# A change to a kernel

A Trainium2 kernel in Tile. Each change is traced through the code before it is run; then its result is given, and at the end why.

## The inputs

From the reference program:

~~~python
kernel_name = 'mk_macaron_d2_jaxref_r8_c251b0'
~~~

The reference program's inputs, by name, type and shape:

~~~text
L0_attn_hidden_states: float32 [4, 512, 128]
L0_attn_wq: float32 [128, 1024]
L0_attn_wk: float32 [128, 1024]
L0_attn_wv: float32 [128, 1024]
L0_attn_wo: float32 [1024, 128]
L0_attn_rel_emb: float32 [32, 16]
L0_ffn_W_r: float32 [128, 128]
L0_ffn_W_k: float32 [128, 128]
L0_ffn_W_v: float32 [128, 128]
L0_ffn_mu_r: float32 [128]
L0_ffn_mu_k: float32 [128]
L1_attn_Wz: float32 [128, 128]
L1_attn_bz: float32 [128]
L1_attn_Wh: float32 [128, 128]
L1_attn_bh: float32 [128]
L1_attn_gamma: float32 [128]
L1_attn_beta: float32 [128]
L1_ffn_wqkv: float32 [2, 128, 1536]
L1_ffn_q_scale: float32 [2, 64]
L1_ffn_k_scale: float32 [2, 64]
L1_ffn_wo: float32 [2, 512, 128]
L1_ffn_ln_g: float32 [2, 128]
L1_ffn_ln_b: float32 [2, 128]
L1_ffn_w1: float32 [2, 128, 682]
L1_ffn_b1: float32 [2, 682]
L1_ffn_w2: float32 [2, 341, 128]
L1_ffn_b2: float32 [2, 128]
~~~

## The kernel

This version passes the check below. Lines that stand in the diff are not repeated here, as marked.

~~~python
from contextlib import ExitStack
import concourse.bass as bass
import concourse.tile as tile
from concourse import mybir
from concourse._compat import with_exitstack
FP = mybir.dt.float32
AF = mybir.ActivationFunctionType
ALU = mybir.AluOpType
AX = mybir.AxisListType
PSUM = bass.MemoryType.PSUM
DRAM = bass.MemoryType.DRAM
P = 128
B, T, D = 4, 512, 128
NT = T // P
EPS = 1e-5
H0, DK = 16, 64
NB, MAXD = 32, 128
NPAIR0 = H0 // 2
NREL = 2 * T - 1
WW = 2 * T - P
DEPTH, H1, DH, WIN = 2, 8, 64, 64
INNER = H1 * DH
HID = 341
NHC = 3
KEYS = 2 * WIN
DX = DH + 1
QK_SCALE = 8.0
NEG = -1.0e30
BIG = 3.0e38
V_MUR, V_MUK, V_BZ, V_BH = 0, 1, 2, 3
V_LNG, V_LNB, V_B1A, V_B1G = 4, 6, 8, 14
V_B2, V_GAMMA, V_BETA = 20, 22, 23
NVEC = 24
R_QK = 0
NROW = R_QK + DEPTH * 2 * 2 * DH
@with_exitstack
def tile_macaron(ctx: ExitStack, tc: tile.TileContext, i: dict, out: bass.AP):
    nc = tc.nc
    const = ctx.enter_context(tc.tile_pool(name="const", bufs=1))
    psA = ctx.enter_context(tc.tile_pool(name="psA", bufs=2, space=PSUM))
    psS = ctx.enter_context(tc.tile_pool(name="psS", bufs=4, space=PSUM))
    small = ctx.enter_context(tc.tile_pool(name="small", bufs=4))
    dram = ctx.enter_context(tc.tile_pool(name="dram", bufs=1, space=DRAM))
    def cload(name, shape, src, eng=None):
# ... lines 45 to 53 stand in the diff
    w_k = cload("w_k", [D, D], i["L0_ffn_W_k"], nc.scalar)
# ... lines 55 to 189 stand in the diff
        xc = pool.tile([P, T], FP, tag="xc", name="xc")
        nc.vector.scalar_tensor_tensor(xc, pm, -1.0, src, ALU.mult, ALU.add)
        sq = pool.tile([P, T], FP, tag="hn", name="sqc")
        nc.scalar.activation(sq, xc, AF.Square)
# ... lines 194 to 202 stand in the diff
        return h, ((slice(0, 64), slice(0, T)), (slice(64, 128), slice(1, T + 1)))
    def local_layer(pool, lane, l, box):
        wqkv, wo, w1, w2 = wqkv_sb[l], wo1_sb[l], w1_sb[l], w2_sb[l]
        cs, sn = cos_sb[l], sin_sb[l]
        h = box[0]
        kT, va, vo = lane
        half = DH // 2
        qT = pool.tile([P, H1 // 2, T], FP, tag="qT", name="qT")
        oT = qT
        us, es = {}, {}
        def rotate(t):
            pq = psA.tile([P, 2, INNER], FP, tag="A", name="pq")
            for g in range(2):
                nc.tensor.matmul(
                    pq[:, g, :], lhsT=h[:, t * P : (t + 1) * P],
                    rhs=wqkv[:, g * INNER : (g + 1) * INNER], start=True, stop=True,
                )
            p4 = pq.rearrange("p g (h d) -> p g h d", d=DH)
            sq = pool.tile([P, 2 * INNER], FP, tag="w", name="sq", bufs=3)
            nc.scalar.activation(sq, pq.rearrange("p g c -> p (g c)"), AF.Square)
            u = pool.tile([P, 2 * INNER], FP, tag="u", name="u", bufs=3)
            w = pool.tile([P, 2 * INNER], FP, tag="w", name="w", bufs=3)
            u4 = u.rearrange("p (g h d) -> p g h d", g=2, d=DH)
            w4 = w.rearrange("p (g h d) -> p g h d", g=2, d=DH)
            ct = cs[:, t].unsqueeze(2).to_broadcast([P, 2, H1, DH])
            st = sn[:, t].unsqueeze(2).to_broadcast([P, 2, H1, DH])
            nc.vector.tensor_tensor(u4, p4, ct, ALU.mult)
            nc.vector.tensor_tensor(w4[..., :half], p4[..., half:], st[..., :half], ALU.mult)
# ... lines 231 to 239 stand in the diff
                u3, u3, rn.unsqueeze(2).to_broadcast([P, 2 * H1, DH]), ALU.mult
            )
            us[t] = u
        def values(t):
            pv = psS.tile([P, H1, DH], FP, tag="S", name="pv")
            nc.tensor.matmul(
                pv, lhsT=h[:, t * P : (t + 1) * P], rhs=wqkv[:, 2 * INNER :], start=True, stop=True
            )
            nc.scalar.copy(va[:, t, :, :DH], pv)
        def turn(t):
            u = us.pop(t)
            for g in range(2):
                ptp = psS.tile([P, H1 // 2, P], FP, tag="S", name="ptp")
                for pr in range(H1 // 2):
                    c = g * INNER + pr * P
                    nc.tensor.transpose(ptp[:, pr, :], u[:, c : c + P], ident)
                if g == 0:
                    nc.scalar.copy(qT[:, :, t * P : (t + 1) * P], ptp)
                else:
                    nc.scalar.copy(kT[:, :, WIN + t * P : WIN + (t + 1) * P], ptp)
        def soften(t):
            sc = psA.tile([P, 2, H1 // 2, KEYS], FP, tag="A", name="sc")
            for pr in range(H1 // 2):
                for blk in range(2):
                    q0 = t * P + blk * WIN
                    for j in range(2):
                        hp = slice(j * DH, (j + 1) * DH)
                        nc.tensor.matmul(
                            sc[blk * WIN : (blk + 1) * WIN, j, pr, :], lhsT=qT[hp, pr, q0 : q0 + WIN],
                            rhs=kT[hp, pr, q0 : q0 + KEYS], start=True, stop=True,
                        )
            e = pool.tile([P, H1, KEYS], FP, tag="e", name="e", bufs=3)
            mask = mask_sb[:, 0 if t == 0 else 1, :].unsqueeze(1).to_broadcast([P, H1, KEYS])
            nc.vector.tensor_tensor(e, sc.rearrange("p j r k -> p (j r) k"), mask, ALU.add)
            mx = small.tile([P, H1], FP, tag="mx", name="mx")
            nc.vector.tensor_reduce(mx, e, AX.X, ALU.max)
# ... lines 276 to 282 stand in the diff
            pT = pool.tile([P, H1, P], FP, tag="pT", name="pT")
            for j in range(2):
                ptp = psS.tile([P, H1 // 2, P], FP, tag="S", name="ptp")
                for pr in range(H1 // 2):
                    nc.tensor.transpose(ptp[:, pr, :], e[:, j * (H1 // 2) + pr, :], ident)
                nc.scalar.copy(pT[:, j * (H1 // 2) : (j + 1) * (H1 // 2), :], ptp)
            o = pool.tile([P, H1, DH], FP, tag="o", name="o")
            for r in range(2):
                po = psS.tile([P, H1 // 2, DX], FP, tag="S", name="po")
                for hh in range(H1 // 2):
                    hd = r * (H1 // 2) + hh
                    for blk in range(2):
                        nc.tensor.matmul(
                            po[blk * WIN : (blk + 1) * WIN, hh, :],
                            lhsT=pT[:, (hd % 2) * (H1 // 2) + hd // 2, blk * WIN : (blk + 1) * WIN],
                            rhs=(va if blk else vo)[:, t, hd, :], start=True, stop=True,
                        )
                rc = small.tile([P, H1 // 2, 1], FP, tag="rc", name="rc")
                nc.vector.reciprocal(rc, po[:, :, DH:])
                nc.vector.tensor_tensor(
                    o[:, r * (H1 // 2) : (r + 1) * (H1 // 2), :], po[:, :, :DH],
                    rc.to_broadcast([P, H1 // 2, DH]), ALU.mult,
                )
            of = o.rearrange("p h d -> p (h d)")
            ptp = psS.tile([P, H1 // 2, P], FP, tag="S", name="pto")
            for pr in range(H1 // 2):
                nc.tensor.transpose(ptp[:, pr, :], of[:, pr * P : (pr + 1) * P], ident)
            nc.scalar.copy(oT[:, :, t * P : (t + 1) * P], ptp)
        for t in range(NT):
            values(t)
            rotate(t)
            if t == NT - 1:
                nc.sync.dma_start(out=vo[64:128], in_=va[0:64])
                nc.sync.dma_start(out=vo[0:64, 1:], in_=va[64:128, : NT - 1])
            if t > 0:
                turn(t - 1)
                soften(t - 1)
            yield
        turn(NT - 1)
        soften(NT - 1)
        yield
        for t in range(NT):
            weigh(t)
            yield
        pj = psS.tile([P, T], FP, tag="S", name="pj")
        for pr in range(H1 // 2):
            nc.tensor.matmul(
                pj, lhsT=wo[:, pr, :], rhs=oT[:, pr, :], start=(pr == 0), stop=(pr == H1 // 2 - 1)
            )
        h2, parts = shifted(pool, "h2")
        for rows_, cols in parts:
            nc.vector.tensor_tensor(h2[rows_, cols], pj[rows_, :], h[rows_, cols], ALU.add)
        yield
        xc, rs = centred(pool, h2[:, :T])
        hn = pool.tile([P, T], FP, tag="hn", name="hn")
        nc.gpsimd.tensor_tensor(hn, xc, rs, ALU.mult)
        yield
        hid = pool.tile([P, NHC, T], FP, tag="hid", name="hid", bufs=1)
        for c in range(NHC):
            n = min(P, HID - c * P)
            pag = psA.tile([P, 2, T], FP, tag="A", name="pag")
            for g in range(2):
# ... lines 345 to 351 stand in the diff
        yield
        pf = psS.tile([P, T], FP, tag="S", name="pf")
        for c in range(NHC):
            n = min(P, HID - c * P)
            nc.tensor.matmul(
                pf, lhsT=w2[:n, c, :], rhs=hid[:n, c, :], start=(c == 0), stop=(c == NHC - 1)
            )
        h3, parts = shifted(pool, "h")
        for rows_, cols in parts:
            nc.vector.scalar_tensor_tensor(
                h3[rows_, cols], pf[rows_, :], vecs[rows_, V_B2 + l : V_B2 + l + 1], h2[rows_, cols],
                ALU.add, ALU.add,
            )
        box[0] = h3
        yield
    def local_stage(pool, lane, b):
        xT = xTs[b]
        xc, rs = centred(pool, xT)
        h, parts = shifted(pool, "h")
        for rows_, cols in parts:
            nc.gpsimd.tensor_tensor(h[rows_, cols], xc[rows_, :], rs[rows_, :], ALU.mult)
        yield
        box = [h]
        for l in range(DEPTH):
            yield from local_layer(pool, lane, l, box)
        for rows_, cols in parts:
            nc.vector.scalar_tensor_tensor(
                xT[rows_, :], box[0][rows_, cols], 0.5, xT[rows_, :], ALU.mult, ALU.add
            )
        yield
    def recurrence(pool, b):
        xT = xTs[b]
        xc, rs = centred(pool, xT)
        y = pool.tile([P, T], FP, tag="hn", name="y")
        nc.gpsimd.tensor_tensor(y, xc, rs, ALU.mult)
        pzh = psA.tile([P, 2, T], FP, tag="A", name="pzh")
# ... lines 388 to 398 stand in the diff
        nc.gpsimd.tensor_tensor(z, z, ra, ALU.mult)
        yield
        hT = pool.tile([P, T], FP, tag="ge", name="hT")
        nc.vector.tensor_tensor_scan(hT, co, z, 0.0, ALU.mult, ALU.add)
        nc.vector.scalar_tensor_tensor(xT, y, vec(V_BETA), xT, ALU.add, ALU.add)
        yield
        xc, rs = centred(pool, hT)
# ... lines 406 to 435 stand in the diff
            nc.scalar.dma_start(out=rel, in_=i["L0_attn_rel_emb"])
            onehot = rpool.tile([NB, NREL], FP, tag="onehot", name="onehot")
            nc.scalar.dma_start(out=onehot, in_=i["onehot"])
            trow = rpool.tile([H0, NREL], FP, tag="trow", name="trow")
            prel = psA.tile([P, 2, T], FP, tag="A", name="prel")
            nc.tensor.matmul(prel[:H0, 0, :], lhsT=rel, rhs=onehot[:, :T], start=True, stop=True)
            nc.tensor.matmul(prel[:H0, 1, : T - 1], lhsT=rel, rhs=onehot[:, T:], start=True, stop=True)
            nc.scalar.copy(trow[:, :T], prel[:H0, 0, :])
            nc.scalar.copy(trow[:, T:], prel[:H0, 1, : T - 1])
            nc.sync.dma_start(out=tdram, in_=trow)
        rows = l0w.tile([P, NROW], FP, tag="rows", name="rows")
        nc.scalar.dma_start(out=rows, in_=i["rows"].partition_broadcast(P))
        wqkv_sb, wo1_sb, w1_sb, w2_sb, cos_sb, sin_sb = [], [], [], [], [], []
        for l in range(DEPTH):
            wqkv_sb.append(cload(f"wqkv{l}", [D, 3 * INNER], i["L1_ffn_wqkv"][l]))
            wo1_sb.append(
                cload(f"wo{l}", [P, H1 // 2, D], i["L1_ffn_wo"][l].rearrange("(c p) d -> p c d", p=P))
            )
            w1_sb.append(cload(f"w1{l}", [D, 2 * HID], i["L1_ffn_w1"][l]))
            t = const.tile([P, NHC, D], FP, tag=f"w2{l}", name=f"w2{l}")
            nf = HID // P
            nc.sync.dma_start(
                out=t[:, :nf, :], in_=i["L1_ffn_w2"][l, : nf * P].rearrange("(c p) d -> p c d", p=P)
            )
            nc.sync.dma_start(out=t[: HID - nf * P, nf, :], in_=i["L1_ffn_w2"][l, nf * P :])
# ... lines 461 to 474 stand in the diff
            for tab, which in ((cos_sb[l], 0), (sin_sb[l], 1)):
                c0 = R_QK + (2 * l + which) * 2 * DH
                sc = rows[:, c0 : c0 + 2 * DH].unsqueeze(1).to_broadcast([P, NT, 2 * DH])
                tf = tab.rearrange("p n g d -> p n (g d)")
                nc.gpsimd.tensor_tensor(tf, tf, sc, ALU.mult)
        b1_sb = const.tile([P, DEPTH, 2, NHC], FP, tag="b1", name="b1")
        for l in range(DEPTH):
            pb = psS.tile([P, 2, NHC], FP, tag="S", name="pb")
            for g in range(2):
                for c in range(NHC):
                    n = min(P, HID - c * P)
                    c0 = g * HID + c * P
                    nc.tensor.matmul(
                        pb[:n, g, c : c + 1], lhsT=w1_sb[l][:, c0 : c0 + n], rhs=vec(V_LNB + l),
                        start=True, stop=True,
                    )
                    v0 = (V_B1G if g else V_B1A) + l * NHC + c
                    nc.vector.tensor_tensor(
# ... lines 493 to 525 stand in the diff
            nc.gpsimd.memset(kT[:, :, 0:WIN], 0.0)
            va = pool.tile([P, NT, H1, DX], FP, tag=f"va{n}", name="va", bufs=1)
            nc.gpsimd.memset(va[:, :, :, DH:], 1.0)
            vo = pool.tile([P, NT, H1, DX], FP, tag=f"vo{n}", name="vo", bufs=1)
            nc.gpsimd.memset(vo[0:64, 0], 0.0)
# ... lines 531 to 543 stand in the diff
    ident = np.eye(P, dtype=f4)
    flip = np.ascontiguousarray(ident[::-1])
    rel = np.arange(-(T - 1), T)
    far = np.abs(rel)
    start = np.array([8, 12, 16, 23, 32, 46, 64, 91])
    bucket = np.where(far < 8, far, 7 + (far[:, None] >= start).sum(1)) + np.where(rel > 0, NB // 2, 0)
    onehot = (np.arange(NB)[:, None] == bucket).astype(f4)
    p, c = np.arange(P)[:, None] % WIN, np.arange(KEYS)[None, :]
    seen = (c >= p) & (c <= p + WIN)
    first = seen & ((c >= WIN) | (np.arange(P)[:, None] >= WIN))
    mask = np.stack([first, seen], axis=1)
    mask = np.where(mask, f4(0.0), f4(NEG)).astype(f4)
    half = np.arange(0, DH, 2, dtype=f4)
    inv = (f4(1.0) / f4(10000.0) ** (half / f4(DH))).astype(f4)
    t = np.arange(T, dtype=f4)
    freqs = (t[:, None] * inv[None, :]).astype(f4).astype(np.float64)
    base = ((half + f4(0.4 * DH)) / f4(1.4 * DH)).astype(np.float64)
    scale = base[None, :] ** (((t - T // 2) / f4(WIN // 2)).astype(np.float64)[:, None])
    def table(a, signed):
        q, k = QK_SCALE * a * scale, a / scale
        both = np.stack([np.concatenate([-v if signed else v, v], axis=1) for v in (q, k)], axis=1)
        return np.ascontiguousarray(both.reshape(NT, P, 2, DH).transpose(1, 0, 2, 3).astype(f4))
    return {
        "ident": ident, "flip": flip, "onehot": onehot, "mask": mask,
        "cos": table(np.cos(freqs), False), "sin": table(np.sin(freqs), True),
    }
_WEIGHTS = [
    "L0_attn_wq", "L0_attn_wk", "L0_attn_wv", "L0_attn_wo", "L0_attn_rel_emb",
    "L1_attn_Wz", "L1_attn_Wh", "L1_ffn_wqkv", "L1_ffn_wo", "L1_ffn_w1", "L1_ffn_w2",
]
def _packed(inputs):
    import numpy as np
    vecs = np.zeros((P, NVEC), np.float32)
    vecs[:, V_MUR], vecs[:, V_MUK] = inputs["L0_ffn_mu_r"], inputs["L0_ffn_mu_k"]
    vecs[:, V_BZ], vecs[:, V_BH] = inputs["L1_attn_bz"], inputs["L1_attn_bh"]
    for l in range(DEPTH):
        vecs[:, V_B2 + l] = inputs["L1_ffn_b2"][l]
        vecs[:, V_LNG + l], vecs[:, V_LNB + l] = inputs["L1_ffn_ln_g"][l], inputs["L1_ffn_ln_b"][l]
        for c in range(NHC):
            n = min(P, HID - c * P)
            b1 = inputs["L1_ffn_b1"][l]
            vecs[:n, V_B1A + l * NHC + c] = b1[c * P : c * P + n]
            vecs[:n, V_B1G + l * NHC + c] = b1[HID + c * P : HID + c * P + n]
    vecs[:, V_GAMMA], vecs[:, V_BETA] = inputs["L1_attn_gamma"], inputs["L1_attn_beta"]
    parts = []
    for l in range(DEPTH):
        q, k = inputs["L1_ffn_q_scale"][l], inputs["L1_ffn_k_scale"][l]
        half = DH // 2
        parts += [q, k, q[half:], q[:half], k[half:], k[:half]]
    return {"vecs": vecs, "rows": np.concatenate(parts).astype(np.float32)}
def kernel(**inputs):
    import numpy as _np
    import concourse.bacc as _bacc
    import concourse.tile as _tile
    from concourse import mybir as _mybir
    from concourse.bass_utils import run_bass_kernel_spmd as _run
    inputs = {k: _np.asarray(v) for k, v in inputs.items()}
    sent = {"x": inputs["L0_attn_hidden_states"]}
    sent |= {k: inputs[k] for k in _WEIGHTS} | _packed(inputs) | _constants()
    sent |= {k: inputs[k].T for k in ("L0_ffn_W_r", "L0_ffn_W_k", "L0_ffn_W_v")}
    nc = _bacc.Bacc("TRN2", target_bir_lowering=False, num_devices=1)
    arrays, args = {}, {}
    for name, a in sent.items():
        a = _np.ascontiguousarray(a)
        arrays[f"in_{name}_dram"] = a
        args[name] = nc.dram_tensor(
            f"in_{name}_dram", a.shape, _mybir.dt.from_np(a.dtype), kind="ExternalInput"
        ).ap()
    out = nc.dram_tensor("out_0_dram", (B, T, D), FP, kind="ExternalOutput").ap()
    with _tile.TileContext(nc) as tc:
        tile_macaron(tc, args, out)
    r = _run(nc, [arrays], core_ids=[0])
    return r.results[0]["out_0_dram"]
~~~

## The check

Each version is built for the chip and then run in the instruction-level simulator with its race detector on. The run must end, and the outputs must be finite and agree with the reference within bounds. A version can fail by a data race, a semaphore race, a deadlock, NaN or inf, wrong values, a read of memory that it has not written, or a refusal by the build. The simulator fills memory that was never written with NaN and refuses most reads of bytes that still belong to an earlier tile. Tile gives a tile its slot at its first write; tiles of one tag take their slots in the order in which the code first writes them, while other ready work may be reordered; a deadlock over slots is found when the kernel is built.

## Change 1, to the kernel above

~~~diff
--- before.py
+++ after.py
@@ -45,9 +45,11 @@
         t = const.tile(shape, FP, tag=name, name=name)
         (eng or nc.sync).dma_start(out=t, in_=src)
         return t
-    x = const.tile([P, B, NT, D], FP, tag="x", name="x")
+    xin = ctx.enter_context(tc.tile_pool(name="xin", bufs=1))
+    xs = [xin.tile([P, NT, D], FP, tag=f"x{b}", name="x") for b in range(B)]
     for b in range(B):
-        nc.sync.dma_start(out=x[:, b], in_=i["x"][b].rearrange("(n p) d -> p n d", p=P))
+        nc.sync.dma_start(out=xs[b], in_=i["x"][b].rearrange("(n p) d -> p n d", p=P))
+    xTs = [const.tile([P, T], FP, tag=f"xT{b}", name="xT") for b in range(B)]
     ident = cload("ident", [P, P], i["ident"], nc.scalar)
     vecs = cload("vecs", [P, NVEC], i["vecs"], nc.scalar)
     w_r = cload("w_r", [D, D], i["L0_ffn_W_r"], nc.scalar)
@@ -55,135 +57,43 @@
     w_v = cload("w_v", [D, D], i["L0_ffn_W_v"], nc.scalar)
     eps = const.tile([P, 1], FP, tag="eps", name="eps")
     nc.gpsimd.memset(eps, EPS)
+    tiny = const.tile([P, 2], FP, tag="tiny", name="tiny")
+    nc.gpsimd.memset(tiny[:, 0:1], -1e-24)
+    nc.gpsimd.memset(tiny[:, 1:2], 1e-24)
+    ones_sb = const.tile([P, P], FP, tag="ones", name="ones")
+    nc.gpsimd.memset(ones_sb, 1.0 / D)
     def vec(col, n=P):
         return vecs[:n, col : col + 1]
-    def layernorm(src, dst):
-        st = small.tile([P, NT, nc.vector.BN_STATS_DIM], FP, tag="st", name="st")
-        mv = small.tile([P, NT, nc.vector.BN_AGGR_DIM], FP, tag="mv", name="mv")
-        for t in range(NT):
-            nc.vector.bn_stats(st[:, t, :], src[:, t, :])
-            nc.vector.bn_aggr(mv[:, t, :], st[:, t, :])
-        rstd = small.tile([P, NT], FP, tag="rstd", name="rstd")
-        nc.scalar.activation(rstd, mv[:, :, 1], AF.Sqrt, bias=eps)
-        nc.vector.reciprocal(rstd, rstd)
-        for t in range(NT):
-            nc.vector.tensor_scalar(
-                dst[:, t, :], src[:, t, :], mv[:, t, 0:1], rstd[:, t : t + 1], ALU.subtract, ALU.mult
-            )
-    def transposed(src):
-        pt = psS.tile([P, T], FP, tag="S", name="pt")
-        for t in range(NT):
-            nc.tensor.transpose(pt[:, t * P : (t + 1) * P], src[:, t, :], ident)
-        return pt
-    def rwkv(pool, b):
-        xb = x[:, b]
-        y = pool.tile([P, NT, D], FP, tag="y", name="y")
-        layernorm(xb, y)
-        pt = transposed(y)
-        yT = pool.tile([P, T + 1], FP, tag="yT", name="yT")
-        nc.gpsimd.memset(yT[:, 0:1], 0.0)
-        nc.scalar.copy(yT[:, 1:], pt)
-        diff = pool.tile([P, T], FP, tag="diff", name="diff")
-        nc.gpsimd.tensor_tensor(diff, yT[:, 1:], yT[:, :T], ALU.subtract)
-        xr = pool.tile([P, T], FP, tag="xr", name="xr")
-        nc.vector.scalar_tensor_tensor(xr, diff, vec(V_MUR), yT[:, :T], ALU.mult, ALU.add)
-        xk = pool.tile([P, T], FP, tag="xk", name="xk")
-        nc.vector.scalar_tensor_tensor(xk, diff, vec(V_MUK), yT[:, :T], ALU.mult, ALU.add)
-        pk = psS.tile([P, T], FP, tag="S", name="pk")
-        nc.tensor.matmul(pk, lhsT=w_k, rhs=xk, start=True, stop=True)
-        kr = pool.tile([P, T], FP, tag="kr", name="kr")
-        nc.scalar.activation(kr, pk, AF.Relu)
-        ka = pool.tile([P, T], FP, tag="ka", name="ka")
-        nc.gpsimd.tensor_tensor(ka, kr, kr, ALU.mult)
-        pr = psA.tile([P, 2, T], FP, tag="A", name="pr")
-        for t in range(NT):
-            s = slice(t * P, (t + 1) * P)
-            nc.tensor.matmul(pr[:, 0, s], lhsT=xr[:, s], rhs=w_r, start=True, stop=True)
-        for t in range(NT):
-            s = slice(t * P, (t + 1) * P)
-            nc.tensor.matmul(pr[:, 1, s], lhsT=ka[:, s], rhs=w_v, start=True, stop=True)
-        r = pool.tile([P, T], FP, tag="r", name="r")
-        nc.scalar.activation(r, pr[:, 0, :], AF.Sigmoid)
-        m = pool.tile([P, T], FP, tag="m", name="m")
-        nc.vector.tensor_tensor(m, pr[:, 1, :], r, ALU.mult)
-        xf = xb.rearrange("p n d -> p (n d)")
-        nc.vector.scalar_tensor_tensor(xf, m, 0.5, xf, ALU.mult, ALU.add)
-    def attention(pool, w, b, bias):
-        wq, wk, wv, wo = w
-        xb = x[:, b]
-        y = pool.tile([P, NT, D], FP, tag="y", name="y", bufs=1)
-        layernorm(xb, y)
-        pt = transposed(y)
-        yT = pool.tile([P, T], FP, tag="yT", name="yT")
-        nc.scalar.copy(yT, pt)
-        v = pool.tile([P, NT, H0 * DK], FP, tag="v", name="v", bufs=1)
-        for t in range(NT):
-            pv = psA.tile([P, 2, T], FP, tag="A", name="pv")
-            for g in range(2):
-                nc.tensor.matmul(
-                    pv[:, g, :], lhsT=yT[:, t * P : (t + 1) * P], rhs=wv[:, g * T : (g + 1) * T],
-                    start=True, stop=True,
-                )
-            nc.scalar.copy(v[:, t, :], pv.rearrange("p g c -> p (g c)"))
-        oT = pool.tile([P, NPAIR0, T], FP, tag="oT", name="oT", bufs=1)
-        for pr in range(NPAIR0):
-            c = slice(pr * P, (pr + 1) * P)
-            pqk = psA.tile([P, 2, T], FP, tag="A", name="pqk")
-            nc.tensor.matmul(pqk[:, 0, :], lhsT=wq[:, c], rhs=yT, start=True, stop=True)
-            nc.tensor.matmul(pqk[:, 1, :], lhsT=wk[:, c], rhs=yT, start=True, stop=True)
-            qkT = pool.tile([P, 2, T], FP, tag="qkT", name="qkT")
-            nc.vector.tensor_copy(qkT[:, 0, :], pqk[:, 0, :])
-            nc.scalar.copy(qkT[:, 1, :], pqk[:, 1, :])
-            pT = [pool.tile([P, NT, T], FP, tag="pT", name="pT", bufs=3) for _ in range(2)]
-            for q in range(NT):
-                sc = psA.tile([P, 2, T], FP, tag="A", name="sc")
-                for j in range(2):
-                    hp = slice(j * DK, (j + 1) * DK)
-                    nc.tensor.matmul(
-                        sc[:, j, :], lhsT=qkT[hp, 0, q * P : (q + 1) * P], rhs=qkT[hp, 1, :],
-                        start=True, stop=True,
+    class Tables:
+        EXP_LN, GELU, SIGMOID = 6, 10, 2
+        def __init__(self):
+            self.set, self.load, self.users = None, None, []
+        @staticmethod
+        def after(ins, earlier):
+            tc.add_manual_dep(
+                ins, earlier.name,
+                mybir.DependencyInfo(mybir.DependencyClass.NoSync, mybir.DependencyReason.DATA),
+                reason="table",
+            )
+        def activation(self, which, *args, **kw):
+            if which != self.set:
+                load = nc.scalar.add_instruction(
+                    mybir.InstLoadActFuncSet(
+                        name=nc.get_next_instruction_name(), engine=mybir.EngineType.Activation,
+                        act_func_set_id=which,
                     )
-                e = pool.tile([P, 2, T], FP, tag="e", name="e", bufs=3)
-                nmx = small.tile([P, 2], FP, tag="nmx", name="nmx")
-                sm = small.tile([P, 2], FP, tag="sm", name="sm")
-                off = T - P - q * P
-                for j in range(2):
-                    nc.vector.tensor_tensor_reduce(
-                        out=e[:, j, :], in0=sc[:, j, :], in1=bias[:, 2 * pr + j, off : off + T],
-                        scale=-1.0, scalar=BIG, op0=ALU.add, op1=ALU.min, accum_out=nmx[:, j : j + 1],
-                    )
-                    nc.scalar.activation(
-                        e[:, j, :], e[:, j, :], AF.Exp, bias=nmx[:, j : j + 1], scale=-1.0,
-                        accum_out=sm[:, j : j + 1],
-                    )
-                nc.vector.reciprocal(sm, sm)
-                nc.gpsimd.tensor_tensor(e, e, sm.unsqueeze(2).to_broadcast([P, 2, T]), ALU.mult)
-                for j in range(2):
-                    ptp = psS.tile([P, NT, P], FP, tag="S", name="ptp")
-                    for k in range(NT):
-                        nc.tensor.transpose(ptp[:, k, :], e[:, j, k * P : (k + 1) * P], ident)
-                    dst = pT[j][:, :, q * P : (q + 1) * P]
-                    if j == 0:
-                        nc.vector.tensor_copy(dst, ptp)
-                    else:
-                        nc.scalar.copy(dst, ptp)
-            po = psS.tile([P, T], FP, tag="S", name="po")
-            for j in range(2):
-                h = 2 * pr + j
-                for k in range(NT):
-                    nc.tensor.matmul(
-                        po[j * DK : (j + 1) * DK, :], lhsT=v[:, k, h * DK : (h + 1) * DK],
-                        rhs=pT[j][:, k, :], start=(k == 0), stop=(k == NT - 1),
-                    )
-            nc.vector.tensor_copy(oT[:, pr, :], po)
-        pj = psS.tile([P, NT, D], FP, tag="S", name="pj")
-        for t in range(NT):
-            for pr in range(NPAIR0):
-                nc.tensor.matmul(
-                    pj[:, t, :], lhsT=oT[:, pr, t * P : (t + 1) * P], rhs=wo[:, pr, :],
-                    start=(pr == 0), stop=(pr == NPAIR0 - 1),
-                )
-        nc.vector.tensor_tensor(xb, pj, xb, ALU.add)
+                ).ins
+                for u in self.users:
+                    self.after(load, u)
+                self.set, self.load, self.users = which, load, []
+            ins = nc.scalar.activation(*args, **kw).ins
+            self.after(ins, self.load)
+            self.users.append(ins)
+    tables = Tables()
+    def act(*args, **kw):
+        func = args[2]
+        which = {AF.Gelu: Tables.GELU, AF.Sigmoid: Tables.SIGMOID}.get(func, Tables.EXP_LN)
+        tables.activation(which, *args, **kw)
     def centred(pool, src):
         pm = psS.tile([P, T], FP, tag="S", name="pm")
         nc.tensor.matmul(pm, lhsT=ones_sb, rhs=src, start=True, stop=True)
@@ -194,9 +104,194 @@
         pv = psS.tile([P, T], FP, tag="S", name="pvar")
         nc.tensor.matmul(pv, lhsT=ones_sb, rhs=sq, start=True, stop=True)
         rs = pool.tile([P, T], FP, tag="rs", name="rs")
-        nc.scalar.activation(rs, pv, AF.Ln, bias=eps)
-        nc.scalar.activation(rs, rs, AF.Exp, scale=-0.5)
+        act(rs, pv, AF.Ln, bias=eps)
+        act(rs, rs, AF.Exp, scale=-0.5)
         return xc, rs
+    def rwkv(pool, b):
+        xT = xTs[b]
+        xc, rs = centred(pool, xT)
+        yT = pool.tile([P, T + 1], FP, tag="yT", name="yT")
+        nc.gpsimd.memset(yT[:, 0:1], 0.0)
+        nc.gpsimd.tensor_tensor(yT[:, 1:], xc, rs, ALU.mult)
+        yield
+        diff = pool.tile([P, T], FP, tag="diff", name="diff")
+        nc.gpsimd.tensor_tensor(diff, yT[:, 1:], yT[:, :T], ALU.subtract)
+        xk = pool.tile([P, T], FP, tag="xk", name="xk")
+        nc.vector.scalar_tensor_tensor(xk, diff, vec(V_MUK), yT[:, :T], ALU.mult, ALU.add)
+        xr = pool.tile([P, T], FP, tag="xr", name="xr")
+        nc.vector.scalar_tensor_tensor(xr, diff, vec(V_MUR), yT[:, :T], ALU.mult, ALU.add)
+        pk = psS.tile([P, T], FP, tag="S", name="pk")
+        nc.tensor.matmul(pk, lhsT=w_k, rhs=xk, start=True, stop=True)
+        kr = pool.tile([P, T], FP, tag="kr", name="kr")
+        nc.scalar.activation(kr, pk, AF.Relu)
+        nc.gpsimd.tensor_tensor(kr, kr, kr, ALU.mult)
+        pr = psS.tile([P, T], FP, tag="S", name="pr")
+        nc.tensor.matmul(pr, lhsT=w_r, rhs=xr, start=True, stop=True)
+        r = pool.tile([P, T], FP, tag="r", name="r")
+        act(r, pr, AF.Sigmoid)
+        yield
+        pv = psS.tile([P, T], FP, tag="S", name="pv")
+        nc.tensor.matmul(pv, lhsT=w_v, rhs=kr, start=True, stop=True)
+        nc.vector.tensor_tensor(r, pv, r, ALU.mult)
+        nc.vector.scalar_tensor_tensor(xT, r, 0.5, xT, ALU.mult, ALU.add)
+        yield
+    def together(runs):
+        turn, runs = 0, list(runs)
+        while runs:
+            for r in list(runs):
+                if turn >= r[1] and next(r[0], "end") == "end":
+                    runs.remove(r)
+            turn += 1
+    def pe(ins):
+        return tc.keep_in_program_order(ins)
+    def attention(pool, wo, tdram):
+        AHEAD = 3
+        units = [(pr, b) for pr in range(NPAIR0) for b in range(B)]
+        yTs, oTs, ws, biases, qkTs, vs, es, pTs = {}, {}, {}, {}, {}, {}, {}, {}
+        flip = pool.tile([P, P], FP, tag="flip", name="flip", bufs=1)
+        nc.scalar.dma_start(out=flip, in_=i["flip"])
+        def prepare(b):
+            xc, rs = centred(pool, xTs[b])
+            yTs[b] = pool.tile([P, T], FP, tag=f"yT{b}", name="yT", bufs=1)
+            nc.gpsimd.tensor_tensor(yTs[b], xc, rs, ALU.mult)
+            oTs[b] = pool.tile([P, NPAIR0, T], FP, tag=f"oT{b}", name="oT", bufs=1)
+        def shear_load(pr):
+            c = slice(pr * P, (pr + 1) * P)
+            ws[pr] = pool.tile([P, 3, P], FP, tag="w", name="w")
+            for g, name in enumerate(("wq", "wk", "wv")):
+                nc.sync.dma_start(out=ws[pr][:, g, :], in_=i["L0_attn_" + name][:, c])
+            us = []
+            for j in range(2):
+                u = pool.tile([P, WW], FP, tag="u", name="u", bufs=3)
+                nc.sync.dma_start(
+                    out=u,
+                    in_=bass.AP(tdram.tensor, tdram.offset + (2 * pr + j) * NREL, [[1, P], [1, WW]]),
+                )
+                us.append(u)
+            return us
+        def shear(pr, j, u):
+            if j == 0:
+                biases[pr] = pool.tile([P, 2, WW], FP, tag="bias", name="bias")
+            pu = psA.tile([P, 2, T], FP, tag="A", name="pu")
+            for g in range(2):
+                s = slice(g * WW // 2, (g + 1) * WW // 2)
+                pe(nc.tensor.matmul(pu[:, g, : WW // 2], lhsT=flip, rhs=u[:, s], start=True, stop=True))
+            nc.scalar.copy(
+                biases[pr][:, j, :].rearrange("p (g c) -> p g c", g=2), pu[:, :, : WW // 2]
+            )
+        def project(n):
+            pr, b = units[n]
+            pqk = psA.tile([P, 2, T], FP, tag="A", name="pqk")
+            pe(nc.tensor.matmul(pqk[:, 0, :], lhsT=ws[pr][:, 0, :], rhs=yTs[b], start=True, stop=True))
+            pe(nc.tensor.matmul(pqk[:, 1, :], lhsT=ws[pr][:, 1, :], rhs=yTs[b], start=True, stop=True))
+            qkTs[n] = pool.tile([P, 2, T], FP, tag="qkT", name="qkT")
+            nc.vector.tensor_copy(qkTs[n][:, 0, :], pqk[:, 0, :])
+            nc.scalar.copy(qkTs[n][:, 1, :], pqk[:, 1, :])
+        def values(n):
+            pr, b = units[n]
+            pv = psS.tile([P, NT, P], FP, tag="S", name="pv")
+            for t in range(NT):
+                pe(nc.tensor.matmul(
+                    pv[:, t, :], lhsT=yTs[b][:, t * P : (t + 1) * P], rhs=ws[pr][:, 2, :],
+                    start=True, stop=True,
+                ))
+            vs[n] = pool.tile([P, NT, P], FP, tag="v", name="v", bufs=3)
+            nc.scalar.copy(vs[n], pv)
+        def scores(s):
+            n, q = divmod(s, NT)
+            pr, b = units[n]
+            qkT, bias = qkTs[n], biases[pr]
+            sc = psA.tile([P, 2, T], FP, tag="A", name="sc")
+            for j in range(2):
+                hp = slice(j * DK, (j + 1) * DK)
+                pe(nc.tensor.matmul(
+                    sc[:, j, :], lhsT=qkT[hp, 0, q * P : (q + 1) * P], rhs=qkT[hp, 1, :],
+                    start=True, stop=True,
+                ))
+            e = pool.tile([P, 2, T], FP, tag="e", name="e", bufs=AHEAD + 1)
+            nmx = small.tile([P, 2], FP, tag="nmx", name="nmx")
+            sm = small.tile([P, 2], FP, tag="sm", name="sm")
+            off = T - P - q * P
+            for j in range(2):
+                nc.vector.tensor_tensor_reduce(
+                    out=e[:, j, :], in0=sc[:, j, :], in1=bias[:, j, off : off + T],
+                    scale=-1.0, scalar=BIG, op0=ALU.add, op1=ALU.min, accum_out=nmx[:, j : j + 1],
+                )
+                act(
+                    e[:, j, :], e[:, j, :], AF.Exp, bias=nmx[:, j : j + 1], scale=-1.0,
+                    accum_out=sm[:, j : j + 1],
+                )
+            nc.vector.reciprocal(sm, sm)
+            nc.gpsimd.tensor_tensor(e, e, sm.unsqueeze(2).to_broadcast([P, 2, T]), ALU.mult)
+            es[s] = e
+        def turn(s):
+            n, q = divmod(s, NT)
+            e, hf = es.pop(s), q // 2
+            if q % 2 == 0:
+                pTs[n, hf] = pool.tile([P, 2, NT, 2 * P], FP, tag="pT", name="pT", bufs=2)
+            for j in range(2):
+                ptp = psS.tile([P, NT, P], FP, tag="S", name="ptp")
+                for k in range(NT):
+                    pe(nc.tensor.transpose(ptp[:, k, :], e[:, j, k * P : (k + 1) * P], ident))
+                dst = pTs[n, hf][:, j, :, (q % 2) * P : (q % 2 + 1) * P]
+                if j == 0:
+                    nc.vector.tensor_copy(dst, ptp)
+                else:
+                    nc.scalar.copy(dst, ptp)
+        def weigh(n, hf):
+            pr, b = units[n]
+            pT = pTs.pop((n, hf))
+            po = psS.tile([P, 2 * P], FP, tag="S", name="po")
+            for k in range(NT):
+                for j in range(2):
+                    pe(nc.tensor.matmul(
+                        po[j * DK : (j + 1) * DK, :], lhsT=vs[n][:, k, j * DK : (j + 1) * DK],
+                        rhs=pT[:, j, k, :], start=(k == 0), stop=(k == NT - 1),
+                    ))
+            nc.vector.tensor_copy(oTs[b][:, pr, hf * 2 * P : (hf + 1) * 2 * P], po)
+        def finish(b):
+            pj = psS.tile([P, T], FP, tag="S", name="pj")
+            for pr in range(NPAIR0):
+                pe(nc.tensor.matmul(
+                    pj, lhsT=wo[:, pr, :], rhs=oTs[b][:, pr, :], start=(pr == 0),
+                    stop=(pr == NPAIR0 - 1),
+                ))
+            nc.vector.tensor_tensor(xTs[b], pj, xTs[b], ALU.add)
+        us = shear_load(0)
+        for j in range(2):
+            shear(0, j, us[j])
+        us = shear_load(1)
+        prepare(0)
+        project(0)
+        values(0)
+        for s in range(AHEAD):
+            scores(s)
+        for s in range(len(units) * NT):
+            n, q = divmod(s, NT)
+            pr, b = units[n]
+            more = n + 1 < len(units)
+            if q == 0 and more:
+                if n < B - 1:
+                    prepare(n + 1)
+                project(n + 1)
+            if s + AHEAD < len(units) * NT:
+                scores(s + AHEAD)
+            turn(s)
+            if q == 0 and n > 0:
+                weigh(n - 1, 1)
+                if n - 1 >= len(units) - B:
+                    finish(units[n - 1][1])
+            if q == 1 and b == B - 2 and pr + 1 < NPAIR0:
+                shear(pr + 1, 0, us[0])
+            if q == 3 and b == B - 2 and pr + 1 < NPAIR0:
+                shear(pr + 1, 1, us[1])
+                us = shear_load(pr + 2) if pr + 2 < NPAIR0 else None
+            if q == 2:
+                weigh(n, 0)
+                if more:
+                    values(n + 1)
+        weigh(len(units) - 1, 1)
+        finish(B - 1)
     def shifted(pool, name):
         h = pool.tile([P, T + 1], FP, tag=name, name=name)
         nc.gpsimd.memset(h[64:128, 0:1], 0.0)
@@ -231,9 +326,9 @@
             nc.vector.tensor_tensor(w4[..., half:], p4[..., :half], st[..., half:], ALU.mult)
             rn = small.tile([P, 2 * H1], FP, tag="rn", name="rn")
             nc.vector.tensor_reduce(rn, sq.rearrange("p (h d) -> p h d", d=DH), AX.X, ALU.add)
-            nc.vector.tensor_scalar(rn, rn, 1e-24, None, ALU.max)
-            nc.scalar.activation(rn, rn, AF.Ln)
-            nc.scalar.activation(rn, rn, AF.Exp, scale=-0.5)
+            nc.scalar.activation(rn, rn, AF.Relu, bias=tiny[:, 0:1])
+            act(rn, rn, AF.Ln, bias=tiny[:, 1:2])
+            act(rn, rn, AF.Exp, scale=-0.5)
             nc.gpsimd.tensor_tensor(u, u, w, ALU.add)
             u3 = u.rearrange("p (h d) -> p h d", d=DH)
             nc.gpsimd.tensor_tensor(
@@ -276,7 +371,7 @@
             nc.gpsimd.tensor_tensor(
                 e, e, mx.unsqueeze(2).to_broadcast([P, H1, KEYS]), ALU.subtract
             )
-            nc.scalar.activation(e, e, AF.Exp)
+            act(e, e, AF.Exp)
             es[t] = e
         def weigh(t):
             e = es.pop(t)
@@ -345,7 +440,7 @@
                 c0 = g * HID + c * P
                 nc.tensor.matmul(pag[:n, g, :], lhsT=w1[:, c0 : c0 + n], rhs=hn, start=True, stop=True)
             ge = pool.tile([P, T], FP, tag="ge", name="ge")
-            nc.scalar.activation(ge[:n], pag[:n, 1, :], AF.Gelu, bias=b1_sb[:n, l, 1, c : c + 1])
+            act(ge[:n], pag[:n, 1, :], AF.Gelu, bias=b1_sb[:n, l, 1, c : c + 1])
             nc.vector.scalar_tensor_tensor(
                 hid[:n, c, :], pag[:n, 0, :], b1_sb[:n, l, 0, c : c + 1], ge[:n], ALU.add, ALU.mult
             )
@@ -388,11 +483,11 @@
         nc.tensor.matmul(pzh[:, 0, :], lhsT=w_z, rhs=y, start=True, stop=True)
         nc.tensor.matmul(pzh[:, 1, :], lhsT=w_h, rhs=y, start=True, stop=True)
         co = pool.tile([P, T], FP, tag="o", name="co")
-        nc.scalar.activation(co, pzh[:, 0, :], AF.Sigmoid, bias=nbz, scale=-1.0)
+        act(co, pzh[:, 0, :], AF.Sigmoid, bias=nbz, scale=-1.0)
         z = pool.tile([P, T], FP, tag="z", name="z", bufs=1)
-        nc.scalar.activation(z, pzh[:, 0, :], AF.Sigmoid, bias=vec(V_BZ))
+        act(z, pzh[:, 0, :], AF.Sigmoid, bias=vec(V_BZ))
         sg = pool.tile([P, T], FP, tag="sg", name="sg", bufs=1)
-        nc.scalar.activation(sg, pzh[:, 1, :], AF.Sigmoid, bias=vec(V_BH))
+        act(sg, pzh[:, 1, :], AF.Sigmoid, bias=vec(V_BH))
         ra = pool.tile([P, T], FP, tag="ra", name="ra", bufs=1)
         nc.vector.tensor_scalar(ra, pzh[:, 1, :], vec(V_BH), 0.0, ALU.add, ALU.max)
         nc.vector.scalar_tensor_tensor(ra, sg, 0.5, ra, ALU.min, ALU.add)
@@ -406,30 +501,21 @@
         nc.gpsimd.tensor_tensor(hT, xc, rs, ALU.mult)
         nc.vector.scalar_tensor_tensor(xT, hT, vec(V_GAMMA), xT, ALU.mult, ALU.add)
         yield
-    def enter(b):
-        pt = transposed(x[:, b])
-        nc.scalar.copy(xTs[b], pt)
-    def leave(b):
+    def leave(pool, b):
         pt = psS.tile([P, NT, D], FP, tag="S", name="pt")
         for t in range(NT):
             nc.tensor.transpose(pt[:, t, :], xTs[b][:, t * P : (t + 1) * P], ident)
-        nc.scalar.copy(x[:, b], pt)
-        nc.sync.dma_start(out=out[b].rearrange("(n p) d -> p n d", p=P), in_=x[:, b])
+        y = pool.tile([P, NT, D], FP, tag="hn", name="y")
+        nc.scalar.copy(y, pt)
+        nc.sync.dma_start(out=out[b].rearrange("(n p) d -> p n d", p=P), in_=y)
     def late(pool, lane, b):
-        enter(b)
         yield from local_stage(pool, lane, b)
         yield from recurrence(pool, b)
         yield from local_stage(pool, lane, b)
-        leave(b)
+        leave(pool, b)
     with tc.tile_pool(name="l0w", bufs=1) as l0w:
-        w0 = []
-        for n in ("wq", "wk", "wv"):
-            t = l0w.tile([D, H0 * DK], FP, tag=n, name=n)
-            nc.sync.dma_start(out=t, in_=i["L0_attn_" + n])
-            w0.append(t)
-        t = l0w.tile([P, NPAIR0, D], FP, tag="wo", name="wo")
-        nc.sync.dma_start(out=t, in_=i["L0_attn_wo"].rearrange("(c p) d -> p c d", p=P))
-        w0.append(t)
+        wo0 = l0w.tile([P, NPAIR0, D], FP, tag="wo", name="wo")
+        nc.sync.dma_start(out=wo0, in_=i["L0_attn_wo"].rearrange("(c p) d -> p c d", p=P))
         tdram = dram.tile([H0, NREL], FP, tag="tdram", name="tdram")
         with tc.tile_pool(name="rel", bufs=1) as rpool:
             rel = rpool.tile([NB, H0], FP, tag="rel", name="rel")
@@ -461,14 +547,16 @@
             w2_sb.append(t)
             cos_sb.append(cload(f"cos{l}", [P, NT, 2, DH], i["cos"], nc.scalar))
             sin_sb.append(cload(f"sin{l}", [P, NT, 2, DH], i["sin"], nc.scalar))
-        ones_sb = const.tile([P, P], FP, tag="ones", name="ones")
-        nc.gpsimd.memset(ones_sb, 1.0 / D)
         mask_sb = cload("mask", [P, 2, KEYS], i["mask"], nc.scalar)
         w_z = cload("w_z", [D, D], i["L1_attn_Wz"], nc.scalar)
         w_h = cload("w_h", [D, D], i["L1_attn_Wh"], nc.scalar)
         with tc.tile_pool(name="rwkv1", bufs=2) as pool:
             for b in range(B):
-                rwkv(pool, b)
+                pt = psS.tile([P, T], FP, tag="S", name="pt")
+                for t in range(NT):
+                    nc.tensor.transpose(pt[:, t * P : (t + 1) * P], xs[b][:, t, :], ident)
+                nc.scalar.copy(xTs[b], pt)
+            together((rwkv(pool, b), 0) for b in range(B))
         nbz = const.tile([P, 1], FP, tag="nbz", name="nbz")
         nc.vector.tensor_scalar(nbz, vec(V_BZ), -1.0, None, ALU.mult)
         for l in range(DEPTH):
@@ -493,33 +581,11 @@
                         b1_sb[:n, l, g, c : c + 1], pb[:n, g, c : c + 1], vec(v0, n), ALU.add
                     )
             nc.vector.tensor_scalar(w1_sb[l], w1_sb[l], vec(V_LNG + l), None, ALU.mult)
-        with tc.tile_pool(name="bias", bufs=1) as bpool:
-            bias = bpool.tile([P, H0, WW], FP, tag="bias", name="bias")
-            with tc.tile_pool(name="shear", bufs=3) as pool:
-                flip = pool.tile([P, P], FP, tag="flip", name="flip", bufs=1)
-                nc.scalar.dma_start(out=flip, in_=i["flip"])
-                for h in range(H0):
-                    u = pool.tile([P, WW], FP, tag="u", name="u")
-                    nc.sync.dma_start(
-                        out=u, in_=bass.AP(tdram.tensor, tdram.offset + h * NREL, [[1, P], [1, WW]])
-                    )
-                    pu = psA.tile([P, 2, T], FP, tag="A", name="pu")
-                    for g in range(2):
-                        s = slice(g * WW // 2, (g + 1) * WW // 2)
-                        nc.tensor.matmul(
-                            pu[:, g, : WW // 2], lhsT=flip, rhs=u[:, s], start=True, stop=True
-                        )
-                    nc.scalar.copy(
-                        bias[:, h, :].rearrange("p (g c) -> p g c", g=2), pu[:, :, : WW // 2]
-                    )
-            with tc.tile_pool(name="attn", bufs=2) as pool:
-                for b in range(B):
-                    attention(pool, w0, b, bias)
+        with tc.tile_pool(name="attn", bufs=2) as pool:
+            attention(pool, wo0, tdram)
     with tc.tile_pool(name="rwkv2", bufs=2) as pool:
-        for b in range(B):
-            rwkv(pool, b)
+        together((rwkv(pool, b), 0) for b in range(B))
     with tc.tile_pool(name="late", bufs=2) as pool:
-        xTs = [pool.tile([P, T], FP, tag=f"xT{b}", name="xT", bufs=1) for b in range(B)]
         lanes = []
         for n in range(2):
             kT = pool.tile([P, H1 // 2, WIN + T], FP, tag=f"kT{n}", name="kT", bufs=1)
@@ -531,13 +597,7 @@
             lanes.append((kT, va, vo))
         LAG = 6
         for b0 in range(0, B, 2):
-            going = [(late(pool, lanes[n], b0 + n), n * LAG) for n in range(2)]
-            step = 0
-            while going:
-                for g in list(going):
-                    if step >= g[1] and next(g[0], "end") == "end":
-                        going.remove(g)
-                step += 1
+            together((late(pool, lanes[n], b0 + n), n * LAG) for n in range(2))
 def _constants():
     import numpy as np
     f4 = np.float32
~~~

### Trace

1. The diff, in order.
 - `x` in `const` becomes four `xs[b]` tiles in pool `xin`; `xTs` (four [128,512] fp32) move from `late` to `const`.
 - `tiny` and `ones_sb` are set up early. `layernorm`, `transposed` and the old `rwkv` and `attention` go away.
 - `Tables` adds explicit activation-table loads with NoSync dependencies; `act` routes functions through it.
 - `rwkv` becomes a generator working on `xTs[b]`, using tags `xc`, `hn`, `rs`, `yT`, `diff`, `xk`, `xr`, `kr`, `r` and PSUM tag `S`.
 - `together` interleaves generators; `attention` is one pipelined run over 32 units.
 - The norm clamp in `rotate` becomes Relu with bias, then Ln with bias.
 - `leave` gains a staging tile with tag `hn`; weights `wq`, `wk`, `wv` are loaded by slices per head pair.
 - `rwkv1` and `rwkv2` call `together((rwkv(pool, b), 0) for b in range(B))`; `late` uses `together` with a lag of 6.

2. New storage. `xs[b]` takes 4*128*4 = 2048 bytes per partition, four of them 8 KiB, the same as the old `x`. The `xTs` add 8 KiB to `const`, but they leave `late`. The full bias table, 16*896*4 = 57344 bytes, is gone. Growth outside the attention pool is small, so no space sum is needed there.

3. Initial transposes: does anything read `xTs[b]` before it is written? The `rwkv1` block runs `nc.tensor.transpose(pt[...], xs[b][:, t, :], ident)` for four t and then `nc.scalar.copy(xTs[b], pt)`, ahead of `together`. `xs[b]` is filled by its DMA and `ident` by `cload`. `ones_sb` and `eps` are memset earlier still. The first reader, `centred`, has every byte written; this closes.

4. Engine rules in `rwkv`. `yT[:, 1:]` is a GpSimd multiply of `xc` and `rs`, both SBUF. `kr` squared on GpSimd is SBUF too. `r` is multiplied by `pv` on VectorE, with one PSUM input. The Trainium skill's PSUM page bars GpSimd from PSUM and allows VectorE one tensor input there; these operands comply.

5. `together` run by hand for `rwkv1`. All four runs have start 0, so turn 0 traces the first segment of b=0,1,2,3, turn 1 the second segment of all four, and turn 2 the third. The pool has `bufs=2` and no tag in `rwkv` overrides it. `psS` has `bufs=4`, and every PSUM tile here has tag `S`.

6. Turn 0: do `xc`, `hn` and `rs` jam? Tag `S` is written pm0, pvar0, pm1, pvar1, pm2, pvar2, pm3, pvar3. `xc0` and `rs0` end at `nc.gpsimd.tensor_tensor(yT[:, 1:], xc, rs, ALU.mult)` in the same segment, so `xc2` can take a slot after run 0's multiply. Each pm ends with its `xc`, each pvar with its `rs`. All eight PSUM tiles can be released without any later turn.

7. Turn 0, `yT`: two slots, four tiles. `yT0` and `yT1` fill them. `yT2`'s memset needs `yT0` released, and the last readers of `yT0` are `diff`, `xk` and `xr` in turn 1. Those come later in the text. Is that already a cycle? The readers of `yT0` need only free `diff`, `xk` and `xr` slots, which are empty for run 0, and no PSUM slot. Other ready work may be reordered ahead of a blocked memset, so these run, `yT0` is released, and `yT2` follows. The wait resolves.

8. Turn 1, order of tag `S`: pk0, pr0, pk1, pr1, pk2, pr2, pk3, pr3. Run 0: `pk0` is released when `nc.scalar.activation(kr, pk, AF.Relu)` writes `kr0`; `pr0` when `act(r, pr, AF.Sigmoid)` writes `r0`. Run 1 does the same with `kr1` and `r1`. Both slots of `kr` and both slots of `r` are then taken, and pk0 to pr1 are released.

9. Turn 1, run 2: when can `kr2` take a slot? `kr0` is last read by `nc.tensor.matmul(pv, lhsT=w_v, rhs=kr, ...)`, after the second `yield`, that is, in turn 2. `r0` is last read by `nc.vector.scalar_tensor_tensor(xT, r, 0.5, ...)`, also in turn 2 and after pv0. So `kr2` and `r2` both wait for pv0 to have been written. Meanwhile pk2 and pr2 hold their PSUM slots, since Relu and Sigmoid are their only readers.

10. Turn 1, run 3. `xk3` and `xr3` do not block: `xk1` and `xr1` end at the matmuls of run 1, and `yT3` follows `yT1`. pk3 and pr3 are written and wait on `kr3` and `r3`, which wait on pv1. Tag `S` now holds pk2, pr2, pk3, pr3: four tiles in four slots.

11. Turn 2: pv0 is the next tile of tag `S`, after pr3. Can the scheduler's freedom write pv0 before pk2? Tiles of one tag are first written in the code's order, so pv0 must follow pr3. It needs a fifth slot. The cycle is: pv0 needs a slot held by pk2, pr2, pk3 or pr3; pk2 needs `kr2`; `kr2` needs `kr0` released; `kr0` needs pv0. The other holders fare no better: pr2 needs `r0`'s release after pv0, pk3 needs `kr1`'s release after pv1, pr3 needs `r1`'s release after pv1, and pv1 follows pv0. Nothing breaks it on any schedule.

12. Could `psA` lend a slot? It is a separate pool with its own tag `A`, and `rwkv` uses none of it. The earlier kernel wrote one `rwkv` body from start to end, so `kr0`'s release stood in the text before `kr1`. The interleaving is what exposes the two-slot depth. `rwkv2` makes the same call and has the same cycle.

13. Remaining places. The late lanes start six turns apart with two runs only. In `attention`, `e` has AHEAD + 1 = 4 slots against three scores ahead plus the current one, which fits. The Relu with bias -1e-24 then Ln with bias 1e-24 reproduces max(rn, 1e-24) up to rounding. `InstLoadActFuncSet` and `tc.keep_in_program_order` depend on builder behaviour that the printed lines do not show, and the Trainium skill does not say; no fault is taken from them.

14. Weighing: no space, operand or unwritten-read fault was found ahead of `rwkv1`. The slot cycle of steps 9 to 11 holds on every schedule, and a slot deadlock is found while the kernel is built, before any value is computed. The forecast is a deadlock over tag `S` with `kr` and `r`, in the first `together` call.

Verdict before the run: it deadlocks (chance of passing: 4 in 100).

### Result

The version was refused by the build.

~~~text
ValueError: Not enough space for pool "attn" with 158 kb per partition, max_allocated=0 in MemoryType.SB. There was 147.96875 kb per partition left
  Pool allocated at kernel.py:584
  line 674, in kernel: tile_macaron(tc, args, out)
~~~

## Trying a fix

Pool "attn" asks for 158 KB per partition and 147.96875 are left. Its tags add up exactly: flip 0.5, yT 8, oT 64, w 3, u 10.5, bias 14, qkT 8, v 6, e 16, pT 16, and 12 for xc, hn and rs. The per-batch oT tiles of the pipelined attention set it off. A repair must save over 10.03 KB without breaking the pipeline. centred can run with one slot per tag, u is read in pairs, and v(n-1) is finished before values(n+1): 6 + 3.5 + 2 saves 11.5. All of these slots are released by work earlier in the code. Steps 9 to 11 also show a slot cycle in both together calls over rwkv, which this refusal hides; one slot per batch removes it.

~~~diff
--- before.py
+++ after.py
@@ -145,5 +145,5 @@
     def pe(ins):
         return tc.keep_in_program_order(ins)
-    def attention(pool, wo, tdram):
+    def attention(pool, npool, wo, tdram):
         AHEAD = 3
         units = [(pr, b) for pr in range(NPAIR0) for b in range(B)]
@@ -152,5 +152,5 @@
         nc.scalar.dma_start(out=flip, in_=i["flip"])
         def prepare(b):
-            xc, rs = centred(pool, xTs[b])
+            xc, rs = centred(npool, xTs[b])
             yTs[b] = pool.tile([P, T], FP, tag=f"yT{b}", name="yT", bufs=1)
             nc.gpsimd.tensor_tensor(yTs[b], xc, rs, ALU.mult)
@@ -163,5 +163,5 @@
             us = []
             for j in range(2):
-                u = pool.tile([P, WW], FP, tag="u", name="u", bufs=3)
+                u = pool.tile([P, WW], FP, tag="u", name="u", bufs=2)
                 nc.sync.dma_start(
                     out=u,
@@ -196,5 +196,5 @@
                     start=True, stop=True,
                 ))
-            vs[n] = pool.tile([P, NT, P], FP, tag="v", name="v", bufs=3)
+            vs[n] = pool.tile([P, NT, P], FP, tag="v", name="v", bufs=2)
             nc.scalar.copy(vs[n], pv)
         def scores(s):
@@ -551,5 +551,5 @@
         w_z = cload("w_z", [D, D], i["L1_attn_Wz"], nc.scalar)
         w_h = cload("w_h", [D, D], i["L1_attn_Wh"], nc.scalar)
-        with tc.tile_pool(name="rwkv1", bufs=2) as pool:
+        with tc.tile_pool(name="rwkv1", bufs=B) as pool:
             for b in range(B):
                 pt = psS.tile([P, T], FP, tag="S", name="pt")
@@ -582,7 +582,7 @@
                     )
             nc.vector.tensor_scalar(w1_sb[l], w1_sb[l], vec(V_LNG + l), None, ALU.mult)
-        with tc.tile_pool(name="attn", bufs=2) as pool:
-            attention(pool, wo0, tdram)
-    with tc.tile_pool(name="rwkv2", bufs=2) as pool:
+        with tc.tile_pool(name="attn", bufs=2) as pool, tc.tile_pool(name="norm", bufs=1) as npool:
+            attention(pool, npool, wo0, tdram)
+    with tc.tile_pool(name="rwkv2", bufs=B) as pool:
         together((rwkv(pool, b), 0) for b in range(B))
     with tc.tile_pool(name="late", bufs=2) as pool:
~~~

The pools attn and norm now take 140.5 + 6 = 146.5 KB, under 147.96875. With B slots per tag each rwkv pool needs about 72 KB, and kr and r no longer wait for pv0. The late pool sums to about 151 KB with l0w's 6 KB given back, so it should just fit. The main risk is a slot cycle through the table ordering in the late lanes, or a fault on a line not printed. Chance of passing: 77 in 100.

The patched version passed the check.

The run confirms that the smaller pools fit and the build ends; it was not run on a chip. The patch cures the shortage, giving up the third slots of `u` and `v` and the second slots of `xc`, `hn` and `rs` in `attention`. No run tested the `rwkv` slots alone. `xin` still holds 8 KiB after `rwkv1`.

## Why change 1 failed

A pool reserves, for each tag, its largest tile times its `bufs`, and that sum must fit beside every pool still open. Before the change `attention` ran one batch from start to end, so one 16 KiB `oT` served all four. The unit order goes through the batches for each head pair, so all four stay open until `finish`. The patch really shrinks what is reserved.

On a chip. The build refuses this version, so no program exists and nothing reaches a chip.

The trace in hindsight. Step 2 went wrong. It noted that the bias table of "57344 bytes, is gone", limited its remark to "Growth outside the attention pool is small", and no later step added up the attention pool. Step 14 reported no space fault only "ahead of `rwkv1`" and then forecast a deadlock as the failure. That forecast was false, since the build stopped at the size of the pool first. Step 13 counted slots of `e` but not bytes of the pool.

The `const` tiles come to about 45 KiB, `l0w` to 6 and `xin` to 8. Taken from the roughly 208 KiB usable that the Trainium skill's SBUF page gives, that leaves about 149 before `small`, so the shortage could be seen from the printed lines.

The cycle of steps 8 to 11 survives a recount: two slots each of `kr` and `r`, four of tag `S`. It is likely real, but no run showed it. The patched version gives `rwkv1` and `rwkv2` `bufs=B`, so `kr2` no longer waits for `kr0`.

To carry over. When a rewrite gives a pool more tags, more slots or larger tiles, as here by keeping several batches' tiles live at once, add up that pool tag by tag with its `bufs` and compare it with what the open pools leave. A large table that disappears does not settle the sum.
